# Group norm, QKV projection and two-head attention with residual add

A Trainium2 kernel in raw Bass, and a series of changes to it. Each change is traced through the code, then its result is given.

The kernel walks 1024 rows (16 images of 64), and each row is one attention problem of 256 tokens and 128 channels. Every engine runs the same `schedule`, in which each stage has a fixed lead or lag in rows, with four rows unrolled per loop trip. `image` holds two images in halves chosen by `par`: while one is processed, the next is loaded, measured by `bn_stats` from row 20 on, and turned into `norm` and `w_norm` during the last twelve rows. Per row, TensorE transposes, projects, scores and sums values, ScalarE copies and takes exponentials, VectorE takes maxima, remainders and divisions, GpSimd makes `p_hi` and adds the residual, and the sync queue moves and transposes data. Counting semaphores, most of them raised once per row or by 16 per DMA, order all of it.

## The reference

~~~python
import numpy as np
import jax
import jax.numpy as jnp
def _softmax(x, axis=-1):
    return jax.nn.softmax(x, axis=axis)
def _gelu(x):
    return jax.nn.gelu(x, approximate=True)
def _silu(x):
    return jax.nn.silu(x)
def _sigmoid(x):
    return jax.nn.sigmoid(x)
def _layernorm(x, axis=-1, eps=1e-5):
    m = jnp.mean(x, axis=axis, keepdims=True)
    v = jnp.var(x, axis=axis, keepdims=True)
    return (x - m) / jnp.sqrt(v + eps)
def _scatter_add(tgt, idx, src, axis=0):
    return tgt.at[idx].add(src)
def _segment_sum(src, seg, n):
    return jax.ops.segment_sum(src, seg, n)
kernel_name = 'mk_conv_preact_d1_conv_nhwc128_6d1b78'
def setup_inputs(seed: int = 0):
    np.random.seed(seed)
    _w = jnp.asarray
    def _rec_inputs():
        import jax
        import jax.numpy as jnp
        _gk = jax.random.key(seed)
        x = -0.000125 + 0.9999 * jax.random.normal(jax.random.fold_in(_gk, 1), (16, 64, 256, 128), jnp.float32)
        return x
    x = _rec_inputs()
    def _L0_conv_setup():
        import jax, jax.numpy as jnp
        import numpy as np
        NUM_HEAD = 2
        key = jax.random.key(seed)
        k1, k2, k3 = jax.random.split(key, 3)
        B, G, L, C = (16, 64, 256, 128)
        x = jax.random.normal(k1, (B, G, L, C), dtype=jnp.float32)
        W_qkv = jax.random.normal(k2, (3 * C, C), dtype=jnp.float32) * C ** (-0.5)
        b_qkv = jax.random.normal(k3, (3 * C,), dtype=jnp.float32) * 0.02
        return {'x': x, 'W_qkv': W_qkv, 'b_qkv': b_qkv}
    _L0_conv_all = _L0_conv_setup()
    _L0_conv_in = {k: v for k, v in _L0_conv_all.items() if k in ('W_qkv', 'b_qkv', )}
    del _L0_conv_all
    return {
        "x": x,
        "L0_conv_W_qkv": _L0_conv_in["W_qkv"],
        "L0_conv_b_qkv": _L0_conv_in["b_qkv"],
    }
def reference(x, L0_conv_W_qkv, L0_conv_b_qkv):
    import jax
    import jax.numpy as jnp
    def _L0_conv_ref(x, W_qkv, b_qkv):
        import jax, jax.numpy as jnp
        import numpy as np
        NUM_HEAD = 2
        B, G, L, C = x.shape
        H = NUM_HEAD
        c = C // H
        scale = C ** 0.5
        qkv = jnp.einsum('bglc,dc->bgld', x, W_qkv) + b_qkv
        qkv = qkv.reshape(B, G, L, 3, H, c).transpose(3, 0, 1, 4, 2, 5)
        q, k, v = (qkv[0], qkv[1], qkv[2])
        score = jnp.einsum('bghlc,bghmc->bghlm', q, k) / scale
        score = jax.nn.softmax(score, axis=-1)
        out = jnp.einsum('bghlm,bghmc->bghlc', score, v)
        out = out.transpose(0, 1, 3, 2, 4).reshape(B, G, L, C)
        return out
    def _gn(v, G=32, eps=1e-5):
        B_, H_, W_, C_ = v.shape
        g = v.reshape(B_, H_, W_, G, C_ // G)
        m = jnp.mean(g, axis=(1, 2, 4), keepdims=True)
        s = jnp.var(g, axis=(1, 2, 4), keepdims=True)
        return ((g - m) / jnp.sqrt(s + eps)).reshape(v.shape)
    def _ln_c(v, eps=1e-6):
        m = jnp.mean(v, axis=-1, keepdims=True)
        s = jnp.var(v, axis=-1, keepdims=True)
        return (v - m) / jnp.sqrt(s + eps)
    def _ln_t(v, eps=1e-5):
        m = jnp.mean(v, axis=-1, keepdims=True)
        s = jnp.var(v, axis=-1, keepdims=True)
        return (v - m) / jnp.sqrt(s + eps)
    def _to_tokens(v):
        B_, H_, W_, C_ = v.shape
        return v.reshape(B_, H_ * W_, C_)
    def _from_tokens(t, like):
        return t.reshape(like.shape)
    x = x + _L0_conv_ref(_gn(x), L0_conv_W_qkv, L0_conv_b_qkv)
    return x
_drawn_inputs = setup_inputs
def setup_inputs(seed=0):
    import zlib
    import numpy as np
    out = dict(_drawn_inputs(seed))
    spreads = {}
    factors = {}
    for name, (base, spread) in spreads.items():
        noise = np.random.default_rng([zlib.crc32(name.encode()), seed]).standard_normal(out[name].shape)
        drawn = base * np.exp(spread * noise) if base else spread * noise
        out[name] = jnp.asarray(drawn.astype(out[name].dtype))
    for name, factor in factors.items():
        out[name] = (out[name] * factor).astype(out[name].dtype)
    return out
~~~

## The kernel

This version passes the check below.

~~~python
import math
from contextlib import ExitStack
import concourse.bass as bass
from concourse import mybir
F32 = mybir.dt.float32
F32R = mybir.dt.float32r
F16 = mybir.dt.float16
I32 = mybir.dt.int32
ALU = mybir.AluOpType
ACT = mybir.ActivationFunctionType
AX = mybir.AxisListType
P = 128
UNROLL = 4
P_SCALE = 2.0 ** 15
V_TOP = 2.0 ** 14
EPS = 1e-5
def groupnorm_attention(nc: bass.Bass, x: bass.AP, w: bass.AP, b: bass.AP, out: bass.AP):
    IMAGES, ROWS, TOK, C = x.shape
    HEADS, GROUPS = 2, 32
    HC = C // HEADS
    GC = C // GROUPS
    J = TOK // P
    BLOCKS = IMAGES * ROWS
    LAST = BLOCKS - 1
    SCALE = 1.0 / math.sqrt(C)
    NORM_COUNT = ROWS * TOK * GC
    HALF_COUNT = ROWS * J * GC // 2
    assert C == P and J == 2 and ROWS * J * GC == 512 and BLOCKS % UNROLL == 0
    FINISH = 12
    STATS_FROM = ROWS - FINISH - GROUPS
    assert STATS_FROM % UNROLL == 0 and FINISH % UNROLL == 0
    X_AHEAD = 2
    MEASURE, LOAD = "measure", "load"
    LOADS = 4
    LB = ROWS // LOADS
    SETTLE = UNROLL
    assert SETTLE + LOADS * UNROLL <= STATS_FROM
    QK, PAIR = HEADS * J * TOK, HEADS * J * J
    x_img = x.rearrange("n r (p j) c -> n p r (j c)", j=J)
    out_rows = out.rearrange("n r (p j) c -> (n r) p (j c)", j=J)
    with ExitStack() as ctx:
        def sb(name, shape, dt=F32):
            return ctx.enter_context(nc.sbuf_tensor(name, shape, dt))
        def bank(name):
            return ctx.enter_context(nc.psum_tensor(name, [P, 512], F32))
        def sem(name):
            return ctx.enter_context(nc.semaphore(name))
        image = sb("image", [P, 2, ROWS, J * C])
        x_ring = sb("x_ring", [P, 4, J * C])
        y_ring = sb("y_ring", [P, 4, J * C])
        xc = sb("xc", [P, 4, TOK])
        qk = sb("qk", [P, 2, 2, TOK])
        prob = sb("prob", [P, 2, QK])
        p_hi = sb("p_hi", [P, 2, QK], F16)
        p_lo = sb("p_lo", [P, 2, QK], F16)
        pt_hi = sb("pt_hi", [P, 4, PAIR, P], F16)
        pt_lo = sb("pt_lo", [P, 4, PAIR, P], F16)
        v_hi = sb("v_hi", [P, 4, J, HEADS, HC + 1], F16)
        v_lo = sb("v_lo", [P, 4, J, HEADS, HC + 1], F16)
        neg_max = sb("neg_max", [P, 2, HEADS, J])
        rsum = sb("rsum", [P, 2, J * HEADS])
        o_norm = sb("o_norm", [P, 2, J * HEADS, HC])
        ident = sb("ident", [P, P])
        w_in = sb("w_in", [P, 3, C])
        b_in = sb("b_in", [P, 3])
        w_t = sb("w_t", [P, 3, C])
        w_norm = sb("w_norm", [P, 2, 3, C])
        bound = sb("bound", [P, 3])
        v_scale = sb("v_scale", [P, 4])
        spread = sb("spread", [P, 2, P])
        vb_row = sb("vb_row", [P, C])
        vb_hi = sb("vb_hi", [P, C], F16)
        vb_split = sb("vb_split", [P, C], F16)
        half_ones = sb("half_ones", [P, P], F16)
        bn = sb("bn", [P, GROUPS, 2, 3])
        first_bn = sb("first_bn", [P, GROUPS, 2 * LOADS, 3])
        first_dev = sb("first_dev", [P, GROUPS, 2 * LOADS])
        st = sb("st", [P, 6, GROUPS])
        dev = sb("dev", [P, GROUPS, 2])
        wide = sb("wide", [P, 2, GROUPS, GC])
        norm = sb("norm", [P, 2, 2])
        mean_of = sb("mean_of", [P, P])
        var_of = sb("var_of", [P, P])
        xt_bank = bank("xt_bank")
        qk_bank = bank("qk_bank")
        v_bank = bank("v_bank")
        s_bank = [[bank(f"s_bank{m}{h}") for h in range(HEADS)] for m in range(2)]
        o_bank = bank("o_bank")
        o_view = o_bank[:, 0:J * HEADS * (HC + 1)].rearrange("p (a c) -> p a c", c=HC + 1)
        first_in = [sem(f"first_in{i}") for i in range(LOADS)]
        loaded = [sem(f"loaded{i}") for i in range(2)]
        ring_in = [sem(f"ring_in{i}") for i in range(2)]
        stored = [sem(f"stored{i}") for i in range(2)]
        hi_in = [sem(f"hi_in{i}") for i in range(2)]
        lo_in = [sem(f"lo_in{i}") for i in range(2)]
        xt_done = sem("xt_done")
        xc_done = sem("xc_done")
        qk_done = sem("qk_done")
        qkc_done = sem("qkc_done")
        v_done = sem("v_done")
        vhi_done = sem("vhi_done")
        vlo_done = sem("vlo_done")
        s_done = sem("s_done")
        max_done = [sem(f"max_done{h}") for h in range(HEADS)]
        exp_done = sem("exp_done")
        phi_done = sem("phi_done")
        plo_done = sem("plo_done")
        pv_done = sem("pv_done")
        rsum_done = sem("rsum_done")
        o_done = sem("o_done")
        y_done = sem("y_done")
        bn_done = sem("bn_done")
        stat_step = sem("stat_step")
        stat_mm = sem("stat_mm")
        w_loaded = sem("w_loaded")
        const_done = sem("const_done")
        setup_dve = sem("setup_dve")
        setup_pe = sem("setup_pe")
        waited = sem("waited")
        STAT_STEPS = 23
        MEANS_READY, SQUARES_READY, RSTD_READY = 1, 7, 21
        STAT_AT = J * HEADS * (HC + 1)
        STAT_MM_AT = (0, 2, 6)
        STAT_OPS_AT = {0: ((1,),), 1: ((2,), (3,), (4,), (5,)), 2: ((6,), (7,)), 3: ((8, 9), (10,), (11,), (12,)),
                       4: ((13,), (14,), (15,), (16,)), 5: ((17,), (18,), (19,), (20,)), 6: ((21,),),
                       7: ((22,), (23,))}
        block = ctx.enter_context(nc.Block())
        def known_below(base, n):
            return isinstance(base, int) and base < n
        def landed(base, v):
            return base * 8 + 16 * (v // 2 + 1)
        def wait_apart(eng, what, count):
            eng.wait_ge(what, count).then_inc(waited, 1)
        def schedule(eng, order, share=None):
            def step(base, first_row, u, par, row=None, what=None):
                def run(lead, stage, *head):
                    v = u + lead
                    if isinstance(base, int) and not 0 <= base + v <= LAST:
                        return
                    if row is None:
                        at = (par, first_row + v)
                    else:
                        at = (par if 0 <= row + lead < ROWS else 1 - par, (row + lead) % ROWS)
                    stage(*head, base, v, at)
                def next_image(place):
                    if what is not None and (place == MEASURE) == (what[0] == MEASURE):
                        share(base, u, par, what, place)
                order(run, next_image)
            def run_image(img, par, first, last):
                g = img * ROWS
                start = SETTLE
                if first:
                    start = 2 * UNROLL
                    for i in range(-2 * UNROLL, start):
                        step(i // UNROLL * UNROLL, i // UNROLL * UNROLL, i % UNROLL, par, None,
                             (LOAD, img + 1, 0) if i == UNROLL else None)
                else:
                    for i in range(SETTLE):
                        step(g + i // UNROLL * UNROLL, 0, i % UNROLL, par, i)
                with eng.Fori(0, (STATS_FROM - start) // UNROLL) as t:
                    for u in range(UNROLL):
                        step(t * UNROLL + g + start, t * UNROLL + start, u, par, None,
                             (LOAD, img + 1, t + (start - SETTLE) // UNROLL) if u == 0 and not last else None)
                with eng.Fori(0, GROUPS // UNROLL) as t:
                    for u in range(UNROLL):
                        step(t * UNROLL + g + STATS_FROM, t * UNROLL + STATS_FROM, u, par, None,
                             None if last else (MEASURE, img + 1, t * UNROLL + u))
                for i in range(FINISH):
                    row = ROWS - FINISH + i
                    step(g + row // UNROLL * UNROLL, 0, row % UNROLL, par, row,
                         None if last else ("finish", img + 1, i))
                if last:
                    for i in range(2 * UNROLL):
                        step(g + ROWS + i // UNROLL * UNROLL, 0, i % UNROLL, par, ROWS + i)
            run_image(0, 0, True, False)
            with eng.Fori(0, IMAGES // 2 - 1) as q:
                for s in range(2):
                    run_image(q * 2 + (1 + s), 1 - s, False, False)
            run_image(IMAGES - 1, (IMAGES - 1) % 2, False, True)
        @block.sync
        def _(sp):
            def refill(base, v, at):
                par, row = at
                if v % 2:
                    return
                k = v % 4 // 2
                if known_below(base, 2 - v):
                    sp.wait_ge(first_in[0], 16)
                if not known_below(base, 4 - v):
                    sp.wait_ge(xt_done, base + (v - 2))
                sp.dma_start(x_ring[:, 2 * k:2 * k + 2, :], image[:, par, bass.ds(row, 2), :]).then_inc(ring_in[k], 16)
            def transpose_high(base, v, at):
                if not known_below(base, 4 - v):
                    wait_apart(sp, pv_done, base + (v - 3))
                wait_apart(sp, phi_done, base + (v + 1))
                sp.dma_start_transpose(pt_hi[:, v % 4, :, :], p_hi[:, v % 2, :]).then_inc(hi_in[v % 2], 16)
            def transpose_low(base, v, at):
                wait_apart(sp, plo_done, base + (v + 1))
                sp.dma_start_transpose(pt_lo[:, v % 4, :, :], p_lo[:, v % 2, :]).then_inc(lo_in[v % 2], 16)
            def store(base, v, at):
                if v % 2:
                    return
                k = v % 4 // 2
                sp.wait_ge(y_done, base + (v + 2))
                sp.dma_start(out_rows[bass.ds(base + v, 2)].rearrange("r p c -> p r c"),
                             y_ring[:, 2 * k:2 * k + 2, :]).then_inc(stored[k], 16)
            sp.dma_start(w_in[:, :, :], w.rearrange("(t d) c -> d t c", d=P)).then_inc(w_loaded, 16)
            for t in range(3):
                sp.dma_start(b_in[:, t:t + 1], b[t * P:(t + 1) * P].rearrange("(d a) -> d a", a=1)).then_inc(w_loaded, 16)
            for part in range(LOADS):
                sp.dma_start(image[:, 0, part * LB:(part + 1) * LB, :],
                             x_img[0, :, part * LB:(part + 1) * LB, :]).then_inc(first_in[part], 16)
            def order(run, next_image):
                run(-2, transpose_low)
                run(+5, refill)
                run(-6, store)
                run(-1, transpose_high)
            schedule(sp, order)
            for k in range(2):
                sp.wait_ge(stored[k], 16 * BLOCKS // 4)
        @block.tensor
        def _(pe):
            def x_transpose(base, v, at):
                m = v % 4
                pe.wait_ge(ring_in[m // 2], base * 4 + 16 * (v // 4 + 1))
                if not known_below(base, 1 - v):
                    pe.wait_ge(xc_done, base + v)
                for j in range(J):
                    mm = pe.transpose(xt_bank[:, j * P:(j + 1) * P], x_ring[:, m, j * C:(j + 1) * C], ident[:, :])
                mm.then_inc(xt_done, 1)
            def project_qk(base, v, at):
                pe.wait_ge(xc_done, base + (v + 1))
                if not known_below(base, 1 - v):
                    pe.wait_ge(qkc_done, base + v)
                for t in range(2):
                    mm = pe.matmul(qk_bank[:, t * TOK:(t + 1) * TOK], w_norm[:, at[0], t, :], xc[:, v % 4, :],
                                   start=True, stop=True)
                mm.then_inc(qk_done, 1)
            def project_v(base, v, at):
                if not known_below(base, 1 - v):
                    pe.wait_ge(vlo_done, base + v)
                pe.matmul(v_bank[:, 0:J * C], half_ones[:, :], vb_split[:, :].unsqueeze(1).broadcast_to([P, J, C]),
                          start=True, stop=False)
                for j in range(J):
                    mm = pe.matmul(v_bank[:, j * C:(j + 1) * C], xc[:, v % 4, j * P:(j + 1) * P],
                                   w_norm[:, at[0], 2, :], start=False, stop=(j == J - 1))
                mm.then_inc(v_done, 1)
            def scores(base, v, at):
                pe.wait_ge(qkc_done, base + (v + 1))
                if not known_below(base, 2 - v):
                    pe.wait_ge(exp_done, base + (v - 1))
                m = v % 2
                for a in range(J):
                    for h in range(HEADS):
                        c = slice(h * HC, (h + 1) * HC)
                        mm = pe.matmul(s_bank[m][h][:, a * TOK:(a + 1) * TOK], qk[c, m, 0, a * P:(a + 1) * P],
                                       qk[c, m, 1, :], start=True, stop=True)
                mm.then_inc(s_done, 1)
            def values(base, v, at):
                pe.wait_ge(hi_in[v % 2], landed(base, v))
                pe.wait_ge(lo_in[v % 2], landed(base, v))
                pe.wait_ge(vlo_done, base + (v + 1))
                if not known_below(base, 1 - v):
                    pe.wait_ge(o_done, base + v)
                m = v % 4
                for h in range(HEADS):
                    for a in range(J):
                        for j in range(J):
                            i = (h * J + a) * J + j
                            for n, (pp, vv) in enumerate(((pt_lo, v_hi), (pt_hi, v_lo), (pt_hi, v_hi))):
                                mm = pe.matmul(o_view[:, a * HEADS + h, :], pp[:, m, i, :], vv[:, m, j, h, :],
                                               start=(j == 0 and n == 0), stop=(j == J - 1 and n == 2))
                mm.then_inc(pv_done, 1)
            def statistics(n, part):
                if part == 0:
                    pe.wait_ge(stat_step, n + MEANS_READY)
                    pe.matmul(o_bank[:, STAT_AT:STAT_AT + GROUPS], mean_of[:, :], st[:, 0, :],
                              start=True, stop=True).then_inc(stat_mm, 1)
                elif part == 1:
                    pe.wait_ge(stat_step, n + SQUARES_READY)
                    pe.matmul(o_bank[:, STAT_AT:STAT_AT + GROUPS], var_of[:, :], st[:, 3, :], start=True, stop=True)
                    pe.transpose(o_bank[:, STAT_AT + GROUPS:STAT_AT + GROUPS + P],
                                 wide[:, 0, :, :].rearrange("p g c -> p (g c)"), ident[:, :]).then_inc(stat_mm, 1)
                else:
                    pe.wait_ge(stat_step, n + RSTD_READY)
                    pe.transpose(o_bank[:, STAT_AT:STAT_AT + P],
                                 wide[:, 1, :, :].rearrange("p g c -> p (g c)"), ident[:, :]).then_inc(stat_mm, 1)
            pe.wait_ge(const_done, 13)
            pe.wait_ge(setup_dve, 5)
            for t in range(3):
                pe.transpose(s_bank[0][0][:, t * P:(t + 1) * P], w_in[:, t, :], ident[:, :])
            for i in range(2):
                mm = pe.transpose(s_bank[0][1][:, i * P:(i + 1) * P], spread[:, i, :], ident[:, :])
            mm.then_inc(setup_pe, 1)
            for part in range(3):
                statistics(0, part)
            pe.wait_ge(stat_step, STAT_STEPS)
            def share(base, u, par, what, place):
                if what[0] == "finish" and what[2] in STAT_MM_AT:
                    pe.wait_ge(o_done, base + (u - 3))
                    statistics(what[1] * STAT_STEPS, STAT_MM_AT.index(what[2]))
            def order(run, next_image):
                run(0, scores)
                run(+1, project_qk)
                run(0, project_v)
                next_image(0)
                run(-3, values)
                run(+3, x_transpose)
            schedule(pe, order, share)
        @block.scalar
        def _(act):
            def x_copy(base, v, at):
                act.wait_ge(xt_done, base + (v + 1))
                if not known_below(base, 4 - v):
                    act.wait_ge(v_done, base + (v - 3))
                act.activation(xc[:, v % 4, :], xt_bank[:, 0:TOK], ACT.Identity,
                               bias=norm[:, at[0], 0:1]).then_inc(xc_done, 1)
            def qk_copy(base, v, at):
                act.wait_ge(qk_done, base + (v + 1))
                if not known_below(base, 2 - v):
                    act.wait_ge(s_done, base + (v - 1))
                for t in range(2):
                    ins = act.activation(qk[:, v % 2, t, :], qk_bank[:, t * TOK:(t + 1) * TOK], ACT.Identity,
                                         bias=b_in[:, t:t + 1])
                ins.then_inc(qkc_done, 1)
            def v_high(base, v, at):
                act.wait_ge(v_done, base + (v + 1))
                if not known_below(base, 4 - v):
                    act.wait_ge(pv_done, base + (v - 3))
                act.activation(v_hi[:, v % 4, :, :, 0:HC],
                               v_bank[:, 0:J * C].rearrange("p (j h c) -> p j h c", j=J, h=HEADS),
                               ACT.Copy).then_inc(vhi_done, 1)
            def exponent(h, base, v, at):
                m = v % 2
                act.wait_ge(max_done[h], base + (v + 1))
                if h == 0 and not known_below(base, 2 - v):
                    act.wait_ge(plo_done, base + (v - 1))
                for a in range(J):
                    c = (h * J + a) * TOK
                    ins = act.activation(prob[:, m, c:c + TOK], s_bank[m][h][:, a * TOK:(a + 1) * TOK], ACT.Exp,
                                         bias=neg_max[:, m, h, a:a + 1])
                if h == HEADS - 1:
                    ins.then_inc(exp_done, 1)
            act.wait_ge(setup_dve, 16)
            def share(base, u, par, what, place):
                if what[0] == LOAD:
                    part = what[2]
                    if not isinstance(what[1], int) or what[1] > 1:
                        act.wait_ge(y_done, (what[1] - 1) * ROWS)
                    rows = bass.ds(part * LB, LB)
                    act.dma_start(image[:, 1 - par, rows, :], x_img[what[1], :, rows, :]).then_inc(loaded[1 - par], 16)
                elif what[0] == "finish" and what[2] == FINISH - X_AHEAD:
                    act.wait_ge(stat_step, (what[1] + 1) * STAT_STEPS)
            def order(run, next_image):
                next_image(0)
                run(-1, exponent, 0)
                run(-1, exponent, 1)
                run(+2, x_copy)
                run(+1, qk_copy)
                run(0, v_high)
            schedule(act, order, share)
        @block.vector
        def _(dve):
            def row_max(h, base, v, at):
                m = v % 2
                dve.wait_ge(s_done, base + (v + 1))
                if not known_below(base, 2 - v):
                    dve.wait_ge(exp_done, base + (v - 1))
                dve.tensor_reduce(neg_max[:, m, h, :], s_bank[m][h][:, :].rearrange("p (a k) -> p a k", a=J),
                                  AX.X, ALU.max, negate=True).then_inc(max_done[h], 1)
            def p_low(base, v, at):
                dve.wait_ge(phi_done, base + (v + 1))
                if not known_below(base, 2 - v):
                    dve.wait_ge(lo_in[v % 2], landed(base, v - 2))
                dve.scalar_tensor_tensor(out=p_lo[:, v % 2, :], in0=prob[:, v % 2, :], scalar=P_SCALE,
                                         in1=p_hi[:, v % 2, :], op0=ALU.mult,
                                         op1=ALU.subtract).then_inc(plo_done, 1)
            def v_low(base, v, at):
                dve.wait_ge(vhi_done, base + (v + 1))
                dve.tensor_tensor(v_lo[:, v % 4, :, :, 0:HC],
                                  v_bank[:, 0:J * C].rearrange("p (j h c) -> p j h c", j=J, h=HEADS),
                                  v_hi[:, v % 4, :, :, 0:HC], ALU.subtract).then_inc(vlo_done, 1)
            def sums(base, v, at):
                dve.wait_ge(pv_done, base + (v + 1))
                dve.reciprocal(rsum[:, v % 2, :], o_view[:, :, HC]).then_inc(rsum_done, 1)
            def divide(base, v, at):
                m = v % 2
                dve.wait_ge(rsum_done, base + (v + 1))
                if not known_below(base, 2 - v):
                    dve.wait_ge(y_done, base + (v - 1))
                dve.scalar_tensor_tensor(out=o_norm[:, m, :, :], in0=o_view[:, :, 0:HC], scalar=v_scale[:, 2:3],
                                         in1=rsum[:, m, :].unsqueeze(2).broadcast_to([P, J * HEADS, HC]),
                                         op0=ALU.mult, op1=ALU.mult).then_inc(o_done, 1)
            def measure(group, par):
                dve.bn_stats(bn[:, bass.ds(group, 1), :, :].rearrange("p g a b -> p (g a b)"),
                             image[:, par, :, :].rearrange("p r (j c) -> p (r j) c", j=J)[:, :, bass.ds(group * GC, GC)]
                             ).then_inc(bn_done, 1)
            def measure_first(part, group):
                ins = dve.bn_stats(first_bn[:, group, 2 * part:2 * part + 2, :].rearrange("p a b -> p (a b)"),
                                   image[:, 0, part * LB:(part + 1) * LB, :].rearrange(
                                       "p r (j c) -> p (r j) c", j=J)[:, :, group * GC:(group + 1) * GC])
                if part == LOADS - 1:
                    ins.then_inc(bn_done, 1)
            def statistics(n, images, par, k, parts, bn, dev):
                if k > 1:
                    dve.wait_ge(stat_step, n + (k - 1))
                if k == 1:
                    dve.wait_ge(bn_done, (images + 1) * GROUPS)
                    ins = dve.tensor_reduce(st[:, 0, :], bn[:, :, :, 1], AX.X, ALU.add)
                elif k == 2:
                    dve.wait_ge(stat_mm, images * 3 + 1)
                    ins = dve.tensor_scalar(st[:, 1, :], o_bank[:, STAT_AT:STAT_AT + GROUPS], 2.0 / parts, None, ALU.mult)
                elif k == 3:
                    ins = dve.tensor_tensor(dev[:, :, :], bn[:, :, :, 1],
                                            st[:, 1, :].unsqueeze(2).broadcast_to([P, GROUPS, parts]), ALU.subtract)
                elif k == 4:
                    ins = dve.tensor_tensor(dev[:, :, :], dev[:, :, :], dev[:, :, :], ALU.mult)
                elif k == 5:
                    ins = dve.scalar_tensor_tensor(out=dev[:, :, :], in0=dev[:, :, :], scalar=HALF_COUNT * 2.0 / parts,
                                                   in1=bn[:, :, :, 2], op0=ALU.mult, op1=ALU.add)
                elif k == 6:
                    ins = dve.tensor_reduce(st[:, 3, :], dev[:, :, :], AX.X, ALU.add)
                elif k == 7:
                    ins = dve.tensor_scalar(wide[:, 0, :, :], st[:, 1, :].unsqueeze(2).broadcast_to([P, GROUPS, GC]),
                                            -1.0, None, ALU.mult)
                elif k == 8:
                    dve.wait_ge(stat_mm, images * 3 + 2)
                    ins = dve.tensor_scalar(st[:, 4, :], o_bank[:, STAT_AT:STAT_AT + GROUPS], EPS, None, ALU.add)
                elif k == 9:
                    ins = dve.tensor_copy(norm[:, par, 0:1], o_bank[:, STAT_AT + GROUPS:STAT_AT + GROUPS + 1])
                elif k == 10:
                    ins = dve.tensor_scalar(st[:, 2, :].bitcast(I32), st[:, 4, :].bitcast(I32), 1, None,
                                            ALU.logical_shift_right)
                elif k == 11:
                    ins = dve.tensor_scalar(st[:, 5, :].bitcast(I32), st[:, 2, :].bitcast(I32), -1.0,
                                            float(0x5F3759DF), ALU.mult, ALU.add)
                elif k in (12, 15, 18):
                    ins = dve.tensor_tensor(st[:, 2, :], st[:, 5, :], st[:, 5, :], ALU.mult)
                elif k in (13, 16, 19):
                    ins = dve.scalar_tensor_tensor(out=st[:, 2, :], in0=st[:, 2, :], scalar=-0.5,
                                                   in1=st[:, 4, :], op0=ALU.mult, op1=ALU.mult)
                elif k in (14, 17, 20):
                    ins = dve.scalar_tensor_tensor(out=st[:, 5, :], in0=st[:, 2, :], scalar=1.5,
                                                   in1=st[:, 5, :], op0=ALU.add, op1=ALU.mult)
                elif k == 21:
                    ins = dve.tensor_copy(wide[:, 1, :, :], st[:, 5, :].unsqueeze(2).broadcast_to([P, GROUPS, GC]))
                elif k == 22:
                    dve.wait_ge(stat_mm, images * 3 + 3)
                    ins = dve.tensor_copy(norm[:, par, 1:2], o_bank[:, STAT_AT:STAT_AT + 1])
                else:
                    assert k == STAT_STEPS
                    ins = dve.tensor_scalar(w_norm[:, par, :, :], w_t[:, :, :], norm[:, par, 1:2], None, ALU.mult)
                ins.then_inc(stat_step, 1)
            n = [0]
            def chain(ins):
                n[0] += 1
                ins.then_inc(setup_dve, 1)
                dve.wait_ge(setup_dve, n[0])
            dve.wait_ge(w_loaded, 64)
            chain(dve.tensor_scalar(w_in[:, 0, :], w_in[:, 0, :], SCALE, None, ALU.mult))
            dve.tensor_reduce(bound[:, 0:1], w_in[:, 2, :], AX.X, ALU.add, apply_absolute_value=True)
            chain(dve.tensor_reduce(bound[:, 1:2], b_in[:, 2:3], AX.X, ALU.add, apply_absolute_value=True))
            chain(dve.tensor_scalar(bound[:, 2:3], bound[:, 0:1], math.sqrt(NORM_COUNT), bound[:, 1:2],
                                    ALU.mult, ALU.add))
            dve.wait_ge(const_done, 4)
            chain(dve.tensor_scalar(spread[:, 0, :], mean_of[:, :], 0.0, bound[:, 2:3], ALU.mult, ALU.add))
            chain(dve.tensor_scalar(spread[:, 1, :], mean_of[:, :], 0.0, b_in[:, 2:3], ALU.mult, ALU.add))
            dve.wait_ge(setup_pe, 1)
            chain(dve.tensor_reduce(v_scale[:, 0:1], s_bank[0][1][:, 0:P], AX.X, ALU.max))
            chain(dve.tensor_scalar(v_scale[:, 0:1], v_scale[:, 0:1], 2.0 ** -60, None, ALU.max))
            chain(dve.tensor_scalar(v_scale[:, 1:2].bitcast(I32), v_scale[:, 0:1].bitcast(I32), 0x7F800000, None,
                                    ALU.bitwise_and))
            chain(dve.tensor_scalar(v_scale[:, 2:3], v_scale[:, 1:2], 1.0 / V_TOP, None, ALU.mult))
            chain(dve.reciprocal(v_scale[:, 3:4], v_scale[:, 2:3]))
            chain(dve.tensor_copy(w_t[:, 0:2, :], s_bank[0][0][:, 0:2 * P].rearrange("p (t c) -> p t c", t=2)))
            chain(dve.tensor_scalar(w_t[:, 2, :], s_bank[0][0][:, 2 * P:3 * P], v_scale[:, 3:4], None, ALU.mult))
            chain(dve.tensor_scalar(vb_row[:, :], s_bank[0][1][:, P:2 * P], v_scale[:, 3:4], None, ALU.mult))
            chain(dve.tensor_copy(vb_hi[:, :], vb_row[:, :]))
            chain(dve.tensor_tensor(vb_split[:, :], vb_row[:, :], vb_hi[:, :], ALU.subtract))
            chain(dve.tensor_scalar(b_in[:, 0:1], b_in[:, 0:1], SCALE, None, ALU.mult))
            chain(dve.tensor_copy(vb_split[0:P // 2, :], vb_hi[0:P // 2, :]))
            assert n[0] == 17
            for part in range(LOADS):
                dve.wait_ge(first_in[part], 16)
                for group in range(GROUPS):
                    measure_first(part, group)
            for k in range(1, STAT_STEPS + 1):
                statistics(0, 0, 0, k, 2 * LOADS, first_bn, first_dev)
            dve.wait_ge(stat_step, STAT_STEPS)
            def share(base, u, par, what, place):
                if what[0] == MEASURE:
                    if u == 0:
                        dve.wait_ge(loaded[1 - par], (what[1] - 1 + par) * (8 * LOADS)
                                    + (1 - par) * (16 * LOADS))
                    measure(what[2], 1 - par)
                elif what[0] == "finish":
                    ops = STAT_OPS_AT.get(what[2], ())
                    if place < len(ops):
                        for k in ops[place]:
                            statistics(what[1] * STAT_STEPS, what[1], 1 - par, k, 2, bn, dev)
                    elif place == 0 and what[2] == FINISH - X_AHEAD:
                        dve.wait_ge(stat_step, (what[1] + 1) * STAT_STEPS)
            def order(run, next_image):
                run(-4, sums)
                next_image(0)
                run(-2, p_low)
                next_image(1)
                next_image(2)
                run(-4, divide)
                run(-1, v_low)
                run(0, row_max, 0)
                run(0, row_max, 1)
                next_image(3)
                next_image(MEASURE)
            schedule(dve, order, share)
        @block.gpsimd
        def _(pool):
            def p_high(base, v, at):
                if not known_below(base, 2 - v):
                    wait_apart(pool, hi_in[v % 2], landed(base, v - 2))
                    wait_apart(pool, plo_done, base + (v - 1))
                wait_apart(pool, exp_done, base + (v + 1))
                pool.tensor_scalar(p_hi[:, v % 2, :], prob[:, v % 2, :], P_SCALE, 1.0, ALU.mult,
                                   ALU.mult).then_inc(phi_done, 1)
            def finish(base, v, at):
                par, row = at
                m = v % 4
                pool.wait_ge(o_done, base + (v + 1))
                if not known_below(base, 4 - v):
                    pool.wait_ge(stored[m // 2], base * 4 + 16 * (v // 4))
                pool.tensor_tensor(y_ring[:, m, :], image[:, par, bass.ds(row, 1), :].rearrange("p a c -> p (a c)"),
                                   o_norm[:, v % 2, :, :].rearrange("p a c -> p (a c)"), ALU.add).then_inc(y_done, 1)
            pool.memset(ident[:, :], 0.0).then_inc(const_done, 1)
            pool.memset(mean_of[:, :], 1.0 / (2 * P)).then_inc(const_done, 1)
            pool.memset(var_of[:, :], 1.0 / NORM_COUNT).then_inc(const_done, 1)
            pool.wait_ge(const_done, 3)
            pool.affine_select(out=ident[:, :], in_=ident[:, :], compare_op=ALU.not_equal, fill=1.0, base=0,
                               pattern=[[-1, P]], channel_multiplier=1).then_inc(const_done, 1)
            for m in range(4):
                pool.memset(v_hi[:, m, :, :, HC:HC + 1], 1.0).then_inc(const_done, 1)
                pool.memset(v_lo[:, m, :, :, HC:HC + 1], 0.0).then_inc(const_done, 1)
            pool.memset(half_ones[:, :], 2.0 / P).then_inc(const_done, 1)
            def order(run, next_image):
                run(-4, finish)
                run(-1, p_high)
            schedule(pool, order)
_INS = ["x", "L0_conv_W_qkv", "L0_conv_b_qkv"]
def kernel(**inputs):
    import numpy as _np
    import concourse.bacc as _bacc
    from concourse import mybir as _mybir
    from concourse.bass_utils import run_bass_kernel_spmd as _run
    nc = _bacc.Bacc("TRN2", target_bir_lowering=False, num_devices=1)
    arrays, args = {}, []
    for name in _INS:
        a = _np.ascontiguousarray(inputs[name])
        arrays[f"in_{name}_dram"] = a
        args.append(nc.dram_tensor(f"in_{name}_dram", a.shape, _mybir.dt.from_np(a.dtype), kind="ExternalInput").ap())
    shape = inputs["x"].shape
    args.append(nc.dram_tensor("out_0_dram", shape, _mybir.dt.float32, kind="ExternalOutput").ap())
    groupnorm_attention(nc, *args)
    r = _run(nc, [arrays], core_ids=[0])
    return r.results[0]["out_0_dram"]
~~~

## The check

Each version is built for the chip and then run in the instruction-level simulator with its race detector on. The run must end, and the outputs must be finite and agree with the reference within bounds. A version can fail by a data race (a PSUM bank conflict among them), a semaphore race, a deadlock, NaN or inf, wrong values, a read of memory that it has not written, or a refusal by the build. The simulator fills memory that was never written with NaN and refuses most reads of bytes that still belong to an earlier tile.

## Change 1, to the kernel above

~~~diff
--- before.py
+++ after.py
@@ -30,11 +30,12 @@
     STATS_FROM = ROWS - FINISH - GROUPS
     assert STATS_FROM % UNROLL == 0 and FINISH % UNROLL == 0
     X_AHEAD = 2
-    MEASURE, LOAD = "measure", "load"
+    MEASURE = "measure"
     LOADS = 4
     LB = ROWS // LOADS
     SETTLE = UNROLL
-    assert SETTLE + LOADS * UNROLL <= STATS_FROM
+    LAG = STATS_FROM
+    CHUNKS = ROWS // UNROLL
     QK, PAIR = HEADS * J * TOK, HEADS * J * J
     x_img = x.rearrange("n r (p j) c -> n p r (j c)", j=J)
     out_rows = out.rearrange("n r (p j) c -> (n r) p (j c)", j=J)
@@ -131,8 +132,8 @@
             return base * 8 + 16 * (v // 2 + 1)
         def wait_apart(eng, what, count):
             eng.wait_ge(what, count).then_inc(waited, 1)
-        def schedule(eng, order, share=None):
-            def step(base, first_row, u, par, row=None, what=None):
+        def schedule(eng, order, share=None, bring=None):
+            def step(base, first_row, u, par, row=None, what=None, coming=None):
                 def run(lead, stage, *head):
                     v = u + lead
                     if isinstance(base, int) and not 0 <= base + v <= LAST:
@@ -145,26 +146,34 @@
                 def next_image(place):
                     if what is not None and (place == MEASURE) == (what[0] == MEASURE):
                         share(base, u, par, what, place)
+                if coming is not None and u == 0 and bring is not None:
+                    bring(base, *coming)
                 order(run, next_image)
             def run_image(img, par, first, last):
+                final = isinstance(img, int) and img + 2 >= IMAGES
                 g = img * ROWS
                 start = SETTLE
                 if first:
                     start = 2 * UNROLL
                     for i in range(-2 * UNROLL, start):
-                        step(i // UNROLL * UNROLL, i // UNROLL * UNROLL, i % UNROLL, par, None,
-                             (LOAD, img + 1, 0) if i == UNROLL else None)
+                        if bring is not None and i >= 0:
+                            for c in range(i, CHUNKS - LAG // UNROLL, start):
+                                bring(None, 1, 1, c * UNROLL)
+                        step(i // UNROLL * UNROLL, i // UNROLL * UNROLL, i % UNROLL, par, None, None,
+                             (1, 1, ROWS - LAG + i) if i >= 0 else None)
                 else:
                     for i in range(SETTLE):
-                        step(g + i // UNROLL * UNROLL, 0, i % UNROLL, par, i)
+                        step(g + i // UNROLL * UNROLL, 0, i % UNROLL, par, i, None,
+                             None if last else (img + 1, 1 - par, ROWS - LAG + i))
                 with eng.Fori(0, (STATS_FROM - start) // UNROLL) as t:
                     for u in range(UNROLL):
-                        step(t * UNROLL + g + start, t * UNROLL + start, u, par, None,
-                             (LOAD, img + 1, t + (start - SETTLE) // UNROLL) if u == 0 and not last else None)
+                        step(t * UNROLL + g + start, t * UNROLL + start, u, par, None, None,
+                             None if last else (img + 1, 1 - par, t * UNROLL + (ROWS - LAG + start), first))
                 with eng.Fori(0, GROUPS // UNROLL) as t:
                     for u in range(UNROLL):
                         step(t * UNROLL + g + STATS_FROM, t * UNROLL + STATS_FROM, u, par, None,
-                             None if last else (MEASURE, img + 1, t * UNROLL + u))
+                             None if last else (MEASURE, img + 1, t * UNROLL + u),
+                             None if final else (img + 2, par, t * UNROLL + (STATS_FROM - LAG)))
                 for i in range(FINISH):
                     row = ROWS - FINISH + i
                     step(g + row // UNROLL * UNROLL, 0, row % UNROLL, par, row,
@@ -173,10 +182,11 @@
                     for i in range(2 * UNROLL):
                         step(g + ROWS + i // UNROLL * UNROLL, 0, i % UNROLL, par, ROWS + i)
             run_image(0, 0, True, False)
-            with eng.Fori(0, IMAGES // 2 - 1) as q:
+            with eng.Fori(0, IMAGES // 2 - 2) as q:
                 for s in range(2):
                     run_image(q * 2 + (1 + s), 1 - s, False, False)
-            run_image(IMAGES - 1, (IMAGES - 1) % 2, False, True)
+            for img in range(IMAGES - 3, IMAGES):
+                run_image(img, img % 2, False, img == IMAGES - 1)
         @block.sync
         def _(sp):
             def refill(base, v, at):
@@ -343,13 +353,7 @@
                     ins.then_inc(exp_done, 1)
             act.wait_ge(setup_dve, 16)
             def share(base, u, par, what, place):
-                if what[0] == LOAD:
-                    part = what[2]
-                    if not isinstance(what[1], int) or what[1] > 1:
-                        act.wait_ge(y_done, (what[1] - 1) * ROWS)
-                    rows = bass.ds(part * LB, LB)
-                    act.dma_start(image[:, 1 - par, rows, :], x_img[what[1], :, rows, :]).then_inc(loaded[1 - par], 16)
-                elif what[0] == "finish" and what[2] == FINISH - X_AHEAD:
+                if what[0] == "finish" and what[2] == FINISH - X_AHEAD:
                     act.wait_ge(stat_step, (what[1] + 1) * STAT_STEPS)
             def order(run, next_image):
                 next_image(0)
@@ -358,7 +362,12 @@
                 run(+2, x_copy)
                 run(+1, qk_copy)
                 run(0, v_high)
-            schedule(act, order, share)
+            def bring(base, img, par, row, free=False):
+                if not (free or base is None or known_below(base, LAG)):
+                    act.wait_ge(y_done, base - (LAG - UNROLL))
+                rows = bass.ds(row, UNROLL)
+                act.dma_start(image[:, par, rows, :], x_img[img, :, rows, :]).then_inc(loaded[par], 16)
+            schedule(act, order, share, bring)
         @block.vector
         def _(dve):
             def row_max(h, base, v, at):
@@ -490,8 +499,8 @@
             def share(base, u, par, what, place):
                 if what[0] == MEASURE:
                     if u == 0:
-                        dve.wait_ge(loaded[1 - par], (what[1] - 1 + par) * (8 * LOADS)
-                                    + (1 - par) * (16 * LOADS))
+                        dve.wait_ge(loaded[1 - par], (what[1] - 1 + par) * (8 * CHUNKS)
+                                    + (1 - par) * (16 * CHUNKS))
                     measure(what[2], 1 - par)
                 elif what[0] == "finish":
                     ops = STAT_OPS_AT.get(what[2], ())
~~~

The change replaces the four 16-row loads of each later image with four-row loads issued by `bring` on the Activation queue, and counts `loaded` in `CHUNKS`. Two things are to be checked: whether the `y_done` wait in `bring` covers the last `finish` read of the rows being overwritten, and whether the `coming` arguments name all `CHUNKS` pieces of every image, so that `loaded` reaches the awaited count.

From image 2 on, the `bring` in the step at `base` overwrites global rows base − 20 to base − 17, since `LAG` is 20 and the half holds the image two earlier. It first waits for `y_done` at `base - (LAG - UNROLL)`, which is base − 16. `finish` raises `y_done` once per row in row order, so row base − 17 has been added by then. This place holds.

Image 1 gets 11 direct pieces, 2 from the opening steps and 3 from the loop: all 16. For image 2, the eight `MEASURE` trips of image 0 name rows 0 to 28. The `FINISH` loop's `step` passes no `coming`. Image 1's settling step names row 44 and its four loop trips name 48 to 60. Rows 32, 36 and 40 start no piece, so 13 pieces bring `loaded[0]` to 208.

At image 1's row 20, global row 84, the Vector engine waits for `loaded[0]` at 2 · 128 = 256, having raised `vlo_done` to 84. `project_v` of row 85 needs 85, so `v_done` stays at 85. `v_high` of row 85 needs 86, which parks the Activation queue ahead of any further `bring`. The circle is closed.

Verdict: it deadlocks.

Result: the version deadlocked.

~~~text
DeadlockException: Deadlock detected!
simulate(): machine quiescent with 15 timeline(s) still parked — deadlock:
  Core 0: DVE waits for ACT, ACT waits for PE, PE waits for DVE.
  The program has branches, so an instruction said to be still to come may never run.
  Core 0: DVE is stuck at I-18863 (FusedRegOps, just before kernel.py:404): loaded0 (Sem104) is 208 and must be >= 256. ACT I-10179 (DMACopy, kernel.py:369) adds 16 on each pass of its loop, and ACT is stuck in that loop at I-10462; 4 more instructions would add to it.
  Core 0: ACT is stuck at I-10462 (EventSemaphore, just before kernel.py:340): v_done (Sem118) is 85 and must be >= 86. PE I-3327 (Matmult, kernel.py:255) adds 1 on each pass of its loop, and PE is stuck in that loop at I-3837; 119 more instructions would add to it.
[cut]
~~~

## Change 2, to the kernel above

~~~diff
--- before.py
+++ after.py
@@ -30,11 +30,12 @@
     STATS_FROM = ROWS - FINISH - GROUPS
     assert STATS_FROM % UNROLL == 0 and FINISH % UNROLL == 0
     X_AHEAD = 2
-    MEASURE, LOAD = "measure", "load"
+    MEASURE = "measure"
     LOADS = 4
     LB = ROWS // LOADS
     SETTLE = UNROLL
-    assert SETTLE + LOADS * UNROLL <= STATS_FROM
+    LAG = STATS_FROM
+    CHUNKS = ROWS // UNROLL
     QK, PAIR = HEADS * J * TOK, HEADS * J * J
     x_img = x.rearrange("n r (p j) c -> n p r (j c)", j=J)
     out_rows = out.rearrange("n r (p j) c -> (n r) p (j c)", j=J)
@@ -131,8 +132,8 @@
             return base * 8 + 16 * (v // 2 + 1)
         def wait_apart(eng, what, count):
             eng.wait_ge(what, count).then_inc(waited, 1)
-        def schedule(eng, order, share=None):
-            def step(base, first_row, u, par, row=None, what=None):
+        def schedule(eng, order, share=None, bring=None):
+            def step(base, first_row, u, par, row=None, what=None, coming=None):
                 def run(lead, stage, *head):
                     v = u + lead
                     if isinstance(base, int) and not 0 <= base + v <= LAST:
@@ -145,38 +146,47 @@
                 def next_image(place):
                     if what is not None and (place == MEASURE) == (what[0] == MEASURE):
                         share(base, u, par, what, place)
+                if coming is not None and u == 0 and bring is not None:
+                    bring(base, *coming)
                 order(run, next_image)
             def run_image(img, par, first, last):
+                final = isinstance(img, int) and img + 2 >= IMAGES
                 g = img * ROWS
                 start = SETTLE
                 if first:
                     start = 2 * UNROLL
                     for i in range(-2 * UNROLL, start):
-                        step(i // UNROLL * UNROLL, i // UNROLL * UNROLL, i % UNROLL, par, None,
-                             (LOAD, img + 1, 0) if i == UNROLL else None)
+                        if bring is not None and i >= 0:
+                            for c in range(i, CHUNKS - LAG // UNROLL, start):
+                                bring(None, 1, 1, c * UNROLL)
+                        step(i // UNROLL * UNROLL, i // UNROLL * UNROLL, i % UNROLL, par, None, None,
+                             (1, 1, ROWS - LAG + i) if i >= 0 else None)
                 else:
                     for i in range(SETTLE):
-                        step(g + i // UNROLL * UNROLL, 0, i % UNROLL, par, i)
+                        step(g + i // UNROLL * UNROLL, 0, i % UNROLL, par, i, None,
+                             None if last else (img + 1, 1 - par, ROWS - LAG + i))
                 with eng.Fori(0, (STATS_FROM - start) // UNROLL) as t:
                     for u in range(UNROLL):
-                        step(t * UNROLL + g + start, t * UNROLL + start, u, par, None,
-                             (LOAD, img + 1, t + (start - SETTLE) // UNROLL) if u == 0 and not last else None)
+                        step(t * UNROLL + g + start, t * UNROLL + start, u, par, None, None,
+                             None if last else (img + 1, 1 - par, t * UNROLL + (ROWS - LAG + start), first))
                 with eng.Fori(0, GROUPS // UNROLL) as t:
                     for u in range(UNROLL):
                         step(t * UNROLL + g + STATS_FROM, t * UNROLL + STATS_FROM, u, par, None,
-                             None if last else (MEASURE, img + 1, t * UNROLL + u))
+                             None if last else (MEASURE, img + 1, t * UNROLL + u),
+                             None if final else (img + 2, par, t * UNROLL + (STATS_FROM - LAG)))
                 for i in range(FINISH):
                     row = ROWS - FINISH + i
                     step(g + row // UNROLL * UNROLL, 0, row % UNROLL, par, row,
-                         None if last else ("finish", img + 1, i))
+                         None if last else ("finish", img + 1, i), None if final else (img + 2, par, row - LAG))
                 if last:
                     for i in range(2 * UNROLL):
                         step(g + ROWS + i // UNROLL * UNROLL, 0, i % UNROLL, par, ROWS + i)
             run_image(0, 0, True, False)
-            with eng.Fori(0, IMAGES // 2 - 1) as q:
+            with eng.Fori(0, IMAGES // 2 - 2) as q:
                 for s in range(2):
                     run_image(q * 2 + (1 + s), 1 - s, False, False)
-            run_image(IMAGES - 1, (IMAGES - 1) % 2, False, True)
+            for img in range(IMAGES - 3, IMAGES):
+                run_image(img, img % 2, False, img == IMAGES - 1)
         @block.sync
         def _(sp):
             def refill(base, v, at):
@@ -343,13 +353,7 @@
                     ins.then_inc(exp_done, 1)
             act.wait_ge(setup_dve, 16)
             def share(base, u, par, what, place):
-                if what[0] == LOAD:
-                    part = what[2]
-                    if not isinstance(what[1], int) or what[1] > 1:
-                        act.wait_ge(y_done, (what[1] - 1) * ROWS)
-                    rows = bass.ds(part * LB, LB)
-                    act.dma_start(image[:, 1 - par, rows, :], x_img[what[1], :, rows, :]).then_inc(loaded[1 - par], 16)
-                elif what[0] == "finish" and what[2] == FINISH - X_AHEAD:
+                if what[0] == "finish" and what[2] == FINISH - X_AHEAD:
                     act.wait_ge(stat_step, (what[1] + 1) * STAT_STEPS)
             def order(run, next_image):
                 next_image(0)
@@ -358,7 +362,12 @@
                 run(+2, x_copy)
                 run(+1, qk_copy)
                 run(0, v_high)
-            schedule(act, order, share)
+            def bring(base, img, par, row, free=False):
+                if not (free or base is None or known_below(base, LAG)):
+                    act.wait_ge(y_done, base - (LAG - UNROLL))
+                rows = bass.ds(row, UNROLL)
+                act.dma_start(image[:, par, rows, :], x_img[img, :, rows, :]).then_inc(loaded[par], 16)
+            schedule(act, order, share, bring)
         @block.vector
         def _(dve):
             def row_max(h, base, v, at):
@@ -490,8 +499,8 @@
             def share(base, u, par, what, place):
                 if what[0] == MEASURE:
                     if u == 0:
-                        dve.wait_ge(loaded[1 - par], (what[1] - 1 + par) * (8 * LOADS)
-                                    + (1 - par) * (16 * LOADS))
+                        dve.wait_ge(loaded[1 - par], (what[1] - 1 + par) * (8 * CHUNKS)
+                                    + (1 - par) * (16 * CHUNKS))
                     measure(what[2], 1 - par)
                 elif what[0] == "finish":
                     ops = STAT_OPS_AT.get(what[2], ())
~~~

The change loads each later image in four-row pieces through `bring`, starting, from image 2 on, while the image two before it still occupies the same half of `image`. Two things are to be checked: whether `base - (LAG - UNROLL)` on `y_done` proves that `finish` has read the four rows being overwritten, and whether the pieces cover each image's rows exactly once, with `loaded` matching the `CHUNKS` thresholds.

With `LAG` = 20, the step at `base` overwrites global rows base − 20 to base − 17, and the wait asks `y_done` for base − 16. `finish` raises `y_done` per row. The GPSIMD page of the Trainium skill says each core runs its instructions in order and an instruction completes when all eight cores have, so row base − 17 has been read. That row's `finish` also followed its `o_done`, hence its transpose and the landed `refill`. Image 1's pieces need no wait, because half 1 is still unused.

Image 1 gets rows 0 to 40 directly (11 pieces), 44 and 48 from steps 0 and 4, and 52 to 60 from three trips: 16. A later image gets rows 0 to 28 from eight `MEASURE` trips, 32 to 40 from `FINISH`, 44 from settling and 48 to 60 from four trips: again 16.

Each image adds 256 to its half. The threshold is 128 · (n + 1) for odd image n and 128 · n for even n, the full sum. Pieces of image n + 2 wait until rows of image n are finished, after its measuring, so none can stand in for a missing one. `final` and `last` keep images 14 and 15 from naming image 16 or 17.

Verdict: it passes the check.

Result: the version passed the check.

## Change 3, on top of change 2

~~~diff
--- before.py
+++ after.py
@@ -90,7 +90,7 @@
         o_view = o_bank[:, 0:J * HEADS * (HC + 1)].rearrange("p (a c) -> p a c", c=HC + 1)
         first_in = [sem(f"first_in{i}") for i in range(LOADS)]
         loaded = [sem(f"loaded{i}") for i in range(2)]
-        ring_in = [sem(f"ring_in{i}") for i in range(2)]
+        ring_in = sem("ring_in")
         stored = [sem(f"stored{i}") for i in range(2)]
         hi_in = [sem(f"hi_in{i}") for i in range(2)]
         lo_in = [sem(f"lo_in{i}") for i in range(2)]
@@ -189,16 +189,6 @@
                 run_image(img, img % 2, False, img == IMAGES - 1)
         @block.sync
         def _(sp):
-            def refill(base, v, at):
-                par, row = at
-                if v % 2:
-                    return
-                k = v % 4 // 2
-                if known_below(base, 2 - v):
-                    sp.wait_ge(first_in[0], 16)
-                if not known_below(base, 4 - v):
-                    sp.wait_ge(xt_done, base + (v - 2))
-                sp.dma_start(x_ring[:, 2 * k:2 * k + 2, :], image[:, par, bass.ds(row, 2), :]).then_inc(ring_in[k], 16)
             def transpose_high(base, v, at):
                 if not known_below(base, 4 - v):
                     wait_apart(sp, pv_done, base + (v - 3))
@@ -222,7 +212,6 @@
                              x_img[0, :, part * LB:(part + 1) * LB, :]).then_inc(first_in[part], 16)
             def order(run, next_image):
                 run(-2, transpose_low)
-                run(+5, refill)
                 run(-6, store)
                 run(-1, transpose_high)
             schedule(sp, order)
@@ -232,7 +221,7 @@
         def _(pe):
             def x_transpose(base, v, at):
                 m = v % 4
-                pe.wait_ge(ring_in[m // 2], base * 4 + 16 * (v // 4 + 1))
+                pe.wait_ge(ring_in, base + (v + 1))
                 if not known_below(base, 1 - v):
                     pe.wait_ge(xc_done, base + v)
                 for j in range(J):
@@ -531,6 +520,12 @@
                 wait_apart(pool, exp_done, base + (v + 1))
                 pool.tensor_scalar(p_hi[:, v % 2, :], prob[:, v % 2, :], P_SCALE, 1.0, ALU.mult,
                                    ALU.mult).then_inc(phi_done, 1)
+            def refill(base, v, at):
+                par, row = at
+                if not known_below(base, 4 - v):
+                    wait_apart(pool, xt_done, base + (v - 3))
+                pool.tensor_copy(x_ring[:, v % 4, :],
+                                 image[:, par, bass.ds(row, 1), :].rearrange("p a c -> p (a c)")).then_inc(ring_in, 1)
             def finish(base, v, at):
                 par, row = at
                 m = v % 4
@@ -549,8 +544,10 @@
                 pool.memset(v_hi[:, m, :, :, HC:HC + 1], 1.0).then_inc(const_done, 1)
                 pool.memset(v_lo[:, m, :, :, HC:HC + 1], 0.0).then_inc(const_done, 1)
             pool.memset(half_ones[:, :], 2.0 / P).then_inc(const_done, 1)
+            pool.wait_ge(first_in[0], 16)
             def order(run, next_image):
                 run(-4, finish)
+                run(+5, refill)
                 run(-1, p_high)
             schedule(pool, order)
 _INS = ["x", "L0_conv_W_qkv", "L0_conv_b_qkv"]
~~~

The change moves `refill` of `x_ring` from two-row DMAs on the sync queue to one-row GpSimd copies, with a single `ring_in` counted per row. Two things are to be checked: whether `first_in[0]` and the `xt_done` wait order each copy after the load of its `image` row and the last read of its slot, and whether GpSimd's order of `finish`, `refill` and `p_high` has no circular wait.

GpSimd's copy of row r reads one `image` row and writes slot r % 4 of `x_ring`. `first_in[0]` covers rows 0 to 15 of image 0, hence the unguarded copies of rows 0 to 3. From row 4 on the copy waits for `xt_done` at r − 3, which proves the transpose of row r − 4, the slot's last reader. The Tensor engine's first `x_transpose` follows `stat_step` at 23, so all four `first_in` parts have landed. For later images, `finish` in the same step has waited for an `o_done` that the Vector engine raises after its `loaded` wait. `bring` stays safe: row r is copied nine steps before its `finish`, on the same in-order queue.

In step s, `finish` needs `o_done` s − 3, raised by `divide` in the Vector engine's step s. That `divide` needs `values` from step s − 1 and `y_done` s − 5, from GpSimd's step s − 2. `refill` of row s + 5 needs the transpose of row s + 1, from the Tensor engine's step s − 2, which needs GpSimd's copy from step s − 4. `p_high` needs `exp_done` s, which follows `row_max` from step s − 1. No path leads back to GpSimd's step s.

Verdict: it passes the check.

Result: the version passed the check.
